# A change to a kernel

A Trainium2 kernel in raw Bass. Each change is traced through the code before it is run; then its result is given, and at the end why.

## The inputs

From the reference program:

~~~python
kernel_name = 'mk_adaln_ffn_d1_seqx_r4_1ecc4f'
~~~

The reference program's inputs, by name, type and shape:

~~~text
x: float32 [8, 256, 1024]
itok_B_2_6: int32 [8]
L0_cond_W_gate: float32 [2752, 1024]
L0_cond_W_up: float32 [2752, 1024]
L0_cond_W_down: float32 [1024, 2752]
L0_cond_A_gate: float32 [1, 16, 16, 1024]
L0_cond_B_gate: float32 [1, 16, 2752, 16]
L0_cond_A_up: float32 [1, 16, 16, 1024]
L0_cond_B_up: float32 [1, 16, 2752, 16]
L0_cond_A_down: float32 [1, 16, 16, 2752]
L0_cond_B_down: float32 [1, 16, 1024, 16]
L0_ffn_W_gate: float32 [1024, 8]
L0_ffn_b_gate: float32 [8]
L0_ffn_W_e: float32 [8, 1024, 1024]
L0_ffn_b_e: float32 [8, 1024]
~~~

## The kernel

This version passes the check below. Parts that the changes do not touch are left out, as marked.

~~~python
from contextlib import ExitStack
import concourse.bass as bass
from concourse import mybir
F32 = mybir.dt.float32
F32R = mybir.dt.float32r
BF16 = mybir.dt.bfloat16
I32 = mybir.dt.int32
U32 = mybir.dt.uint32
ALU = mybir.AluOpType
ACT = mybir.ActivationFunctionType
AX = mybir.AxisListType
T = 2048
H = 1024
F = 2752
NG = 4
NC = 22
NU = 65
S2 = 43
NE = 8
NB = 39
NBP = 40
RW = 3
XAT = [S2 + 4, S2 + 7, S2 + 10, S2 + 13]
class Jobs:
    def __init__(self):
        self.jobs = []
    def add(self, key, fn, *args):
        self.jobs.append((key, len(self.jobs), fn, args))
    def run(self, eng):
        for _, _, fn, args in sorted(self.jobs, key=lambda j: j[:2]):
            fn(eng, *args)
def unit_gate(g, c):
    return g * NU + 2 * c
def unit_up(g, c):
    return g * NU + (2 * c + 1 if c < NC - 1 else 2 * c)
def unit_down(g, h, j):
    return g * NU + S2 + 11 * h + j
def piece_list():
    out = [("x", 0, i) for i in range(4)]
    for g in range(NG):
        for n in range(NU):
            if g + 1 < NG and n in XAT:
                out.append(("x", g + 1, XAT.index(n)))
            out.append(("w", g, n))
    for e in range(NE):
        for k in range(8):
            out.append(("e", e, k))
    return out
def build(nc, xp, xn, wp, agu, bgu, bdn, itok, wgt, bg, we, be, cst_f, cst_i, ident_d, ut_d, out):
    pieces = piece_list()
    at = {p: i for i, p in enumerate(pieces)}
    NW = len(pieces) - 64
    ctx = ExitStack()
    with ctx:
        def sb(name, shape, dt):
            return ctx.enter_context(nc.sbuf_tensor(name, shape, dt))
        def sem(name):
            return ctx.enter_context(nc.semaphore(name))
        XO, AO = 0, 8192
        BO = AO + 21 * 1024 + 512
        LO = BO + 2 * 512
        LA = 38 * 32 + 96
        RN = LO + 2 * LA
        R = sb("R", [128, RN], F32R)
        ring = sb("ring", [128, RW * 2048], F32R)
        TT = sb("TT", [96, 3, 512], F32R)
        raw = sb("raw", [128, RW, 1024], F32)
        braw = sb("braw", [96, 2, 512], F32)
        araw = sb("araw", [128, 2, 608], F32)
        ybuf = sb("ybuf", [128, 4, 1024], F32)
        sbuf2 = sb("sbuf2", [128, 4, 512], F32)
        ytp = sb("ytp", [128, 1024], F32)
        ident = sb("ident", [128, 128], F32)
# ... lines 74 to 76 left out
        wg_s = sb("wg_s", [128, 8, 8], F32)
        bg_s = sb("bg_s", [128, 8], F32)
        Lg = sb("Lg", [128, 16, 8], F32)
# ... lines 80 to 88 left out
        meta = sb("meta", [128, 128], I32)
# ... lines 90 to 92 left out
        PS = ctx.enter_context(nc.psum_tensor("PS", [128, 8, 512], F32))
        def x_t(part, k):
            return R[:, XO + part * 4096 + k * 512: XO + part * 4096 + (k + 1) * 512]
        def act_t(c, part):
            o = AO + c * 1024 + part * 512
            return R[:, o:o + 512]
        def b_t(slot):
            return R[0:96, BO + slot * 512: BO + (slot + 1) * 512]
        def a_t(b):
            return R[:, LO + b * LA: LO + (b + 1) * LA]
        def ring_t(n, part):
            o = (n % RW) * 2048 + part * 1024
            return ring[:, o:o + 1024]
        def s_w_t(e, k, part):
            o = (e % 2) * 16384 + k * 2048 + part * 1024
            return R[:, o:o + 1024]
        s_c = sem("s_c")
        s_cb = sem("s_cb")
        s_init = sem("s_init")
        s_idx = sem("s_idx")
        s_raw = [sem(f"s_raw{i}") for i in range(RW)]
        s_hi, s_lo = sem("s_hi"), sem("s_lo")
        s_pe = sem("s_pe")
# ... lines 116 to 122 left out
        s_ya, s_yd = sem("s_ya"), sem("s_yd")
        s_yst = sem("s_yst")
        s_lt, s_lc, s_lg, s_L = sem("s_lt"), sem("s_lc"), sem("s_lg"), sem("s_L")
# ... lines 126 to 134 left out
        y_d = nc.dram_tensor("y_scratch", (T, H), F32).ap()
# ... lines 136 to 148 left out
        def _(sp):
            def load(i):
                kind, a, b = pieces[i]
                if i >= RW:
                    sp.wait_ge(s_lo, i - RW + 1)
                if kind == "x":
                    src = xp[a * 4 + b]
                elif kind == "w":
                    src = wp[b]
                else:
                    src = we[a, b]
                sp.dma_start(raw[:, i % RW, :], src).then_inc(s_raw[i % RW], 16)
            sp.dma_start(raw[:, 0, :], xp[0]).then_inc(s_raw[0], 16)
            sp.dma_start(lorai[:, :], itok.partition_broadcast(128)).then_inc(s_c, 16)
            sp.dma_start(ci[:, :], cst_i).then_inc(s_c, 16)
            for i in range(1, RW):
                load(i)
            for dst, src in ((ident[:, :], ident_d), (ut[:, :], ut_d), (cf[:, :], cst_f), (wg_s[:, :, :], wgt),
                             (bg_s[:, :], bg.partition_broadcast(128))):
                sp.dma_start(dst, src).then_inc(s_cb, 16)
            for i in range(RW, len(pieces)):
                load(i)
        pool = Jobs()
        def ioa(ap):
            return bass.IndirectOffsetOnAxis(ap=ap, axis=0)
        def gather_a(e, g):
            if g == 0:
                e.wait_ge(s_idx, 3)
            else:
                e.wait_ge(s_ll, 2 * g)
            for b in range(2):
                e.indirect_dma_start(out=araw[:, b, :], out_offset=None, in_=agu,
                                     in_offset=ioa(idx_a[:, 2 * g + b:2 * g + b + 1])).then_inc(s_ar, 16)
        def gather_b(e, g, i):
            n = g * 26 + i
            if n >= 2:
                e.wait_ge(s_bl, n - 1)
            if i < NC:
                for b in range(2):
                    e.indirect_dma_start(out=braw[:, n % 2, b * 256:(b + 1) * 256], out_offset=None, in_=bgu,
                                         in_offset=ioa(idx_b[0:96, 2 * g + b, i:i + 1])).then_inc(s_braw[n % 2], 16)
            else:
                h, b = divmod(i - NC, 2)
                e.indirect_dma_start(out=braw[:, n % 2, :], out_offset=None, in_=bdn,
                                     in_offset=ioa(idx_d[0:96, 2 * g + b, h:h + 1])).then_inc(s_braw[n % 2], 16)
        def braw_value(n):
            return 16 * sum(2 if m % 26 < NC else 1 for m in range(n % 2, n + 1, 2))
        def b_use(g, i):
            if i < NC:
                return unit_up(g, i)
            return unit_down(g, (i - NC) // 2, 10)
        def store_y(e, g):
            e.wait_ge(s_ya, 4 * (g + 1))
            e.wait_ge(s_yd, 4 * (g + 1))
            e.dma_start(y_d[g * 512:(g + 1) * 512, :].rearrange("(t p) n -> p t n", p=128),
                        ybuf[:, :, :]).then_inc(s_yst, 16)
        def copy_x(e, g):
            e.dma_start(out[g * 512:(g + 1) * 512, :], xn[g * 512:(g + 1) * 512, :]).then_inc(s_x0, 16)
            if g == 0:
                e.dma_start(out[T:T + 128, :], xn[0:128, :]).then_inc(s_x0, 16)
        for g in range(NG):
            pool.add(g * NU - 30, gather_a, g)
            for i in range(26):
                n = g * 26 + i
                p2 = n - 2
                pool.add(b_use(p2 // 26, p2 % 26) - 6 if n >= 2 else -20, gather_b, g, i)
            pool.add(g * NU + 10, lambda e, g=g: (e.wait_ge(s_pe, g * NU + 6), copy_x(e, g)))
            pool.add(g * NU + NU - 0.5, store_y, g)
        def gather_y(e, b):
            if b == 0:
                e.wait_ge(s_yst, 16 * NG)
                e.wait_ge(s_pm, 2)
                e.wait_ge(s_x0, 16 * (NG + 1))
                e.wait_ge(s_lt, 16)
            if b >= 3:
                e.wait_ge(s_tp, b - 2)
            e.indirect_dma_start(out=ybuf[:, b % 3, :], out_offset=None, in_=y_d,
                                 in_offset=ioa(gidx[:, b:b + 1])).then_inc(s_gd[b % 3], 16)
        def y_lo(e, b):
            e.wait_ge(s_tc, b + 1)
            e.tensor_tensor(ring_t(b % 2, 1), ytp[:, :], ring_t(b % 2, 0), ALU.subtract).then_inc(s_tlo, 1)
        def scatter(e, b):
            e.wait_ge(s_zr, b + 1)
            if b:
                e.wait_ge(s_sc, 16 * b)
            e.indirect_dma_start(out=out, out_offset=ioa(sidx[:, b:b + 1]),
                                 in_=sbuf2[:, 2 * (b % 2):2 * (b % 2) + 2, :].rearrange("p a n -> p (a n)"),
                                 in_offset=None, compute_op=ALU.add).then_inc(s_sc, 16)
        act = Jobs()
        dve = Jobs()
        def arrived(e, i):
            e.wait_ge(s_raw[i % RW], 16 * (i // RW + 1))
        def piece_dst(i, part):
            kind, a, b = pieces[i]
            if kind == "x":
                o = XO + part * 4096 + b * 1024
                return R[:, o:o + 1024]
            return ring_t(a * NU + b, part)
        def split_hi(e, i):
            kind, a, b = pieces[i]
            arrived(e, i)
            if kind == "w":
                n = a * NU + b
                if n >= RW:
                    e.wait_ge(s_pe, n - RW + 1)
            elif a > 0:
                e.wait_ge(s_pe, (a - 1) * NU + S2)
            e.activation(piece_dst(i, 0), raw[:, i % RW, :], ACT.Copy).then_inc(s_hi, 1)
        def split_lo(e, i):
            e.wait_ge(s_hi, i + 1)
            e.tensor_tensor(piece_dst(i, 1), raw[:, i % RW, :], piece_dst(i, 0), ALU.subtract).then_inc(s_lo, 1)
        for i, (kind, a, b) in enumerate(pieces[:NW]):
            if kind == "w":
                key = a * NU + b - RW
            else:
                key = -5 + i * 0.01 if a == 0 else (a - 1) * NU + XAT[b] - RW - 0.1
            if kind == "w" and a == 0 and b < RW:
                key = -3 + b * 0.1
            act.add(key + 0.5, split_hi, i)
            dve.add(key + 0.55, split_lo, i)
        def grp(ap, off):
            return ap[:, 0:38 * 32].rearrange("p (q m) -> p q m", m=32)[:, :, off:off + 16]
        def a_hi(e, g):
            e.wait_ge(s_ar, 32 * (g + 1))
            e.wait_ge(s_init, 1)
            if g:
                e.wait_ge(s_pe, unit_down(g - 1, 0, 1) + 1)
            for b in range(2):
                e.activation(grp(a_t(b), 0), araw[:, b, :].rearrange("p (q m) -> p q m", m=16),
                             ACT.Copy).then_inc(s_lh, 1)
        def a_lo(e, g):
            for b in range(2):
                e.wait_ge(s_lh, 2 * g + b + 1)
                e.tensor_tensor(grp(a_t(b), 16), araw[:, b, :].rearrange("p (q m) -> p q m", m=16),
                                grp(a_t(b), 0), ALU.subtract).then_inc(s_ll, 1)
        def b_hi(e, n):
            e.wait_ge(s_braw[n % 2], braw_value(n))
            if n >= 2:
                e.wait_ge(s_pe, b_use((n - 2) // 26, (n - 2) % 26) + 1)
            e.activation(b_t(n % 2), braw[:, n % 2, :], ACT.Copy).then_inc(s_bh, 1)
        def b_lo(e, n):
            e.wait_ge(s_bh, n + 1)
            m = b_t(n % 2)[32:64, :]
            e.tensor_tensor(m, braw[32:64, n % 2, :], m, ALU.subtract).then_inc(s_bl, 1)
        def t_hi(e, g):
            e.wait_ge(s_t, 2 * g + 1)
            for q in range(2):
                for r in range(2):
                    e.activation(TT[32 * r:32 * r + 32, q, :], PS[32 * q:32 * q + 32, 2, :], ACT.Copy,
                                 scale=0.5).then_inc(s_th, 1)
        def t_lo(e, g):
            e.wait_ge(s_th, 6 * g + 4)
            for q in range(2):
                e.scalar_tensor_tensor(out=TT[64:96, q, :], in0=PS[32 * q:32 * q + 32, 2, :], scalar=0.5,
                                       in1=TT[0:32, q, :], op0=ALU.mult, op1=ALU.subtract).then_inc(s_tl, 1)
        def td_hi(e, g):
            e.wait_ge(s_t, 2 * g + 2)
            for r in range(2):
                e.activation(TT[32 * r:32 * r + 32, 2, :], PS[0:32, 4, :], ACT.Copy, scale=0.5).then_inc(s_th, 1)
        def td_lo(e, g):
            e.wait_ge(s_th, 6 * g + 6)
            e.scalar_tensor_tensor(out=TT[64:96, 2, :], in0=PS[0:32, 4, :], scalar=0.5, in1=TT[0:32, 2, :],
                                   op0=ALU.mult, op1=ALU.subtract).then_inc(s_tl, 1)
        def silu(e, g, c):
            n = g * NC + c
            e.wait_ge(s_pe, unit_gate(g, c) + 1)
            if n >= 2:
                e.wait_ge(s_a, n - 1)
            bank = 2 * (c % 2)
            if c < NC - 1:
                e.activation(sbuf2[:, c % 2, :], PS[:, bank, :], ACT.Silu).then_inc(s_silu, 1)
            else:
                e.wait_ge(s_act, n)
                e.activation(sbuf2[0:64, c % 2, :], PS[0:64, bank, :], ACT.Silu).then_inc(s_silu, 1)
                e.activation(sbuf2[0:64, 2, :], PS[64:128, bank, :], ACT.Copy).then_inc(s_u21, 1)
        def gated(e, g, c):
            n = g * NC + c
# ... lines 326 to 328 left out
            if c < NC - 1:
                e.wait_ge(s_pe, unit_up(g, c) + 1)
                e.tensor_tensor(sbuf2[:, 2 + c % 2, :], sbuf2[:, c % 2, :], PS[:, 2 * (c % 2) + 1, :],
                                ALU.mult).then_inc(s_a, 1)
            else:
                e.wait_ge(s_u21, g + 1)
                e.tensor_tensor(sbuf2[0:64, 2 + c % 2, :], sbuf2[0:64, c % 2, :], sbuf2[0:64, 2, :],
                                ALU.mult).then_inc(s_a, 1)
        def act_hi(e, g, c):
            n = g * NC + c
            e.wait_ge(s_a, n + 1)
            p = 128 if c < NC - 1 else 64
            e.activation(act_t(c, 0)[0:p, :], sbuf2[0:p, 2 + c % 2, :], ACT.Copy).then_inc(s_ah, 1)
        def act_lo(e, g, c):
            n = g * NC + c
            e.wait_ge(s_ah, n + 1)
            if c < NC - 1:
                dst, p = act_t(c, 1), 128
            else:
                dst, p = act_t(c, 0)[64:128, :], 64
            e.tensor_tensor(dst, sbuf2[0:p, 2 + c % 2, :], act_t(c, 0)[0:p, :], ALU.subtract).then_inc(s_act, 1)
        def y_out(e, g, h, tt, s):
            if tt < 3:
                e.wait_ge(s_z, g * 6 + h * 3 + tt + 1)
            else:
                e.wait_ge(s_pe, unit_down(g, h, 10) + 1)
            if g and h == 0:
                e.wait_ge(s_yst, 16 * g)
                e.wait_ge(s_lt, 4 * g)
            dst = ybuf[:, tt, h * 512:(h + 1) * 512]
            if s is s_ya:
                e.activation(dst, PS[:, 4 * h + tt, :], ACT.Copy).then_inc(s, 1)
            else:
                e.tensor_copy(dst, PS[:, 4 * h + tt, :]).then_inc(s, 1)
        def lt_copy(e, q):
            e.wait_ge(s_lt, q + 1)
            if q:
                e.wait_ge(s_lg, q)
            e.activation(ytp[:, :], PS[:, 5:7, :].rearrange("p a n -> p (a n)"), ACT.Copy).then_inc(s_lc, 1)
        def l_add(e, q):
            e.wait_ge(s_lg, q + 1)
            if q == 0:
                e.wait_ge(s_cb, 80)
            e.tensor_tensor(Lg[:, q, :], PS[:, 7, 0:8], bg_s[:, :], ALU.add).then_inc(s_L, 1)
            e.wait_ge(s_L, 3 * q + 1)
            e.max(mx[:, q, :], Lg[:, q, :]).then_inc(s_L, 1)
            e.wait_ge(s_L, 3 * q + 2)
            e.max_index(mi[:, q, :], mx[:, q, :], Lg[:, q, :]).then_inc(s_L, 1)
        for g in range(NG):
            a_key = -4.9 if g == 0 else unit_down(g - 1, 0, 3)
            act.add(a_key, a_hi, g)
            dve.add(a_key, a_lo, g)
            act.add(g * NU - 0.45, t_hi, g)
            dve.add(g * NU - 0.44, t_lo, g)
            act.add(unit_down(g, 0, 0) + 0.6, td_hi, g)
            dve.add(unit_down(g, 0, 0) + 0.61, td_lo, g)
            for i in range(26):
                n = g * 26 + i
                key = -0.45 + 0.01 * n if n < 2 else b_use((n - 2) // 26, (n - 2) % 26) + 0.7
                act.add(key, b_hi, n)
                dve.add(key + 0.01, b_lo, n)
            for c in range(NC):
                act.add(unit_gate(g, c) + 0.1, silu, g, c)
                dve.add(unit_up(g, c) + 0.2, gated, g, c)
                act.add(unit_up(g, c) + 0.3, act_hi, g, c)
                dve.add(unit_up(g, c) + 0.4, act_lo, g, c)
            for h in range(2):
                for tt in range(4):
                    (dve if tt % 2 else act).add(unit_down(g, h, 10) + 0.2, y_out, g, h, tt, s_yd if tt % 2 else s_ya)
            for tt in range(4):
                q = 4 * g + tt
                key = (g + 1) * NU + 2 * tt + 1 + 0.05
                act.add(key, lt_copy, q)
                dve.add(key + 1, l_add, q)
        bias_raw = araw[:, :, :].rearrange("p b n -> p (b n)")[:, 0:1024]
        bias = R[:, 32768:33792]
        def load_bias(e):
            e.wait_ge(s_ll, 2 * NG)
            e.memset(bias_raw, 0.0).then_inc(s_b0, 1)
            e.wait_ge(s_b0, 1)
            e.dma_start(bias_raw[0:8, :], be).then_inc(s_bd, 16)
            e.dma_start(bias_raw[32:40, :], be).then_inc(s_bd, 16)
        def bias_hi(e):
            e.wait_ge(s_bd, 32)
            e.wait_ge(s_pe, NG * NU)
            e.activation(bias, bias_raw, ACT.Copy).then_inc(s_bias, 1)
        def bias_lo(e):
            e.wait_ge(s_bias, 1)
            e.tensor_tensor(bias[32:64, :], bias_raw[32:64, :], bias[32:64, :], ALU.subtract).then_inc(s_bias, 1)
# ... lines 418 to 420 left out
        def blk_hi(e, b):
            e.wait_ge(s_tp, b + 1)
            if b >= 2:
                e.wait_ge(s_blk, b)
            if b == 0:
                e.wait_ge(s_pm, 2)
                e.wait_ge(s_meta, 1)
            tp = PS[:, 2 * (b % 2):2 * (b % 2) + 2, :].rearrange("p a n -> p (a n)")
            if b:
                e.wait_ge(s_tlo, b)
            e.activation(ytp[:, :], tp, ACT.Copy)
            e.activation(ring_t(b % 2, 0), tp, ACT.Copy).then_inc(s_tc, 1)
        def blk_out(e, b):
            e.wait_ge(s_blk, b + 2)
            if b >= 2:
                e.wait_ge(s_sc, 16 * (b - 1))
            z = PS[:, 4 + 2 * (b % 2):6 + 2 * (b % 2), :]
            e.activation(sbuf2[:, 2 * (b % 2):2 * (b % 2) + 2, :], z, ACT.Relu, scale=0.5).then_inc(s_zr, 1)
# ... lines 439 to 453 left out
        def _(e):
            act.run(e)
            for b in range(NB):
                blk_hi(e, b)
                if b:
                    blk_out(e, b - 1)
            blk_out(e, NB - 1)
        RT = ytp
        OB = ring[:, 0:32 * NBP].rearrange("p (q b) -> p q b", b=NBP)
        OR = ring[:, 32 * NBP:32 * NBP + 4096].rearrange("p (q r) -> p q r", r=128)
        @block.vector
        def _(e):
            n = [0]
            def link(ins):
                n[0] += 1
                ins.then_inc(s_v, 1)
                e.wait_ge(s_v, n[0])
# ... lines 471 to 478 left out
            e.scalar_tensor_tensor(out=idx_d[:, :, :], in0=l3.to_broadcast([128, 8, 2]), scalar=32.0,
                                   in1=cD.rearrange("p (o c) -> p o c", o=1).to_broadcast([128, 8, 2]),
                                   op0=ALU.mult, op1=ALU.add).then_inc(s_idx, 3)
            dve.run(e)
            def bc(ap, shape):
                return ap.to_broadcast(shape)
            idf = RT[:, 0:32].rearrange("p (t s) -> p t s", s=2)
            oh = [RT[:, 32 + 128 * s:160 + 128 * s].rearrange("p (t e) -> p t e", e=8) for s in range(2)]
            e.wait_ge(s_L, 48)
            link(e.tensor_copy(idf, mi[:, :, 0:2]))
            for s in range(2):
# ... lines 490 to 520 left out
            OB4 = OB.rearrange("p (t s) b -> p t (s b)", s=2)
            link(e.tensor_tensor(OB4, OB4, bc(tok1.rearrange("p (t o) -> p t o", o=1), [128, 16, 2 * NBP]), ALU.mult))
            for i in range(4):
                e.tensor_tensor(OR[:, 8 * i:8 * i + 8, :], bc(io128.rearrange("p (o r) -> p o r", o=1), [128, 8, 128]),
                                bc(rf[:, 8 * i:8 * i + 8].rearrange("p (q o) -> p q o", o=1), [128, 8, 128]),
                                ALU.is_equal).then_inc(s_oh, 1)
            eb = RT[:, 672:712]
            cm2 = RT[:, 0:320].rearrange("p (b e) -> p b e", e=8)
            link(e.tensor_tensor(cm2, bc(io40.rearrange("p (b o) -> p b o", o=1), [128, NBP, 8]),
                                 bc(cb.rearrange("p (o e) -> p o e", o=1), [128, NBP, 8]), ALU.is_ge))
            link(e.tensor_reduce(eb, cm2, AX.X, ALU.add))
            link(e.tensor_scalar(eb, eb, 7.0, None, ALU.min))
            link(e.tensor_copy(meta[:, 80:80 + NBP], eb))
            link(e.tensor_scalar(meta[:, 0:NBP], meta[:, 80:80 + NBP], 1, None, ALU.bitwise_and))
            link(e.tensor_scalar(meta[:, NBP:2 * NBP], eb, 8.0, float(NW + 8), ALU.mult, ALU.add))
            link(e.tensor_scalar(meta[:, 120:128], cb, 1.0, None, ALU.add))
            e.tensor_tensor(oE[:, :], eb, ecol.to_broadcast([128, NBP]), ALU.is_equal).then_inc(s_meta, 1)
            e.wait_ge(s_rk, 2)
            pm1, isz = RT[:, 712:752], RT[:, 752:792]
            PM = PS[:, 1, 0:NBP]
            link(e.tensor_scalar(pm1, PM, -1.0, None, ALU.add))
            link(e.tensor_scalar(isz, PM, 0.0, dump, ALU.is_equal, ALU.mult))
            e.tensor_scalar(gidx[:, :], pm1, 0.0, None, ALU.max).then_inc(s_pm, 1)
            e.tensor_tensor(sidx[:, :], pm1, isz, ALU.add).then_inc(s_pm, 1)
            e.wait_ge(s_pe, NG * NU)
            for ex in range(NE):
                if ex >= 2:
                    e.wait_ge(s_blk, e.value_load(meta[0:1, 118 + ex:119 + ex], min_val=1, max_val=NB + 1))
                for k in range(8):
                    i = NW + ex * 8 + k
                    arrived(e, i)
                    link(e.tensor_copy(s_w_t(ex, k, 0), raw[:, i % RW, :]))
                    e.tensor_tensor(s_w_t(ex, k, 1), raw[:, i % RW, :], s_w_t(ex, k, 0), ALU.subtract).then_inc(s_lo, 1)
        @block.tensor
        def _(e):
            def mm3(out_, hi, lo, whi, wlo, start, stop=False):
                e.matmul(out_, hi, whi, start=start, stop=False)
                e.matmul(out_, hi, wlo, start=False, stop=False)
                return e.matmul(out_, lo, whi, start=False, stop=stop)
            def lora_in(g):
                e.wait_ge(s_lo, at[("x", g, 3)] + 1)
                e.wait_ge(s_ll, 2 * g + 2)
                if g:
                    e.wait_ge(s_ya, 4 * g - 2)
                    e.wait_ge(s_yd, 4 * g - 2)
                for b in range(2):
                    for k in range(8):
                        for part in range(2):
                            m = e.matmul(PS[:, 2, b * 256:(b + 1) * 256], a_t(b)[:, k * 64:k * 64 + 128],
                                         x_t(part, k)[:, b * 256:(b + 1) * 256], start=(k == 0 and part == 0),
                                         stop=(k == 7 and part == 1))
                m.then_inc(s_t, 1)
            def lora_out(g, c, bank, q, last):
                n = g * 26 + c
                e.wait_ge(s_bl, n + 1)
                e.wait_ge(s_tl, 3 * g + 2)
                for b in range(2):
                    o = b * 256 + q * 128
                    m = e.matmul(PS[:, bank, b * 256:(b + 1) * 256], b_t(n % 2)[:, o:o + 128],
                                 TT[:, q, b * 256:(b + 1) * 256], start=False, stop=last and b == 1)
                return m
            def first(g, c, q):
                n = g * NU + 2 * c + q
                bank = 2 * (c % 2) + q
                m0 = g * NC + c
                e.wait_ge(s_lo, at[("w", g, 2 * c + q)] + 1)
                if m0 >= 2:
                    if q == 0:
                        e.wait_ge(s_silu, m0 - 1)
                    else:
                        e.wait_ge(s_a, m0 - 1)
                if c % 2 == 0 and g:
                    e.wait_ge(s_u21, g)
                w = [ring_t(n, 0), ring_t(n, 1)]
                for k in range(8):
                    sl = slice(k * 128, (k + 1) * 128)
                    e.matmul(PS[:, bank, :], w[0][:, sl], x_t(0, k), start=(k == 0), stop=False)
                    e.matmul(PS[:, bank, :], w[0][:, sl], x_t(1, k), start=False, stop=False)
                    e.matmul(PS[:, bank, :], w[1][:, sl], x_t(0, k), start=False, stop=False)
                if c == NC - 1:
                    lora_out(g, c, bank, 0, False)
                    lora_out(g, c, bank, 1, True).then_inc(s_pe, 1)
                else:
                    lora_out(g, c, bank, q, True).then_inc(s_pe, 1)
            def lora_down_in(g, c):
                e.wait_ge(s_act, g * NC + c + 1)
                if c == 0 and g:
                    e.wait_ge(s_ya, 4 * g)
                for part in range(2 if c < NC - 1 else 1):
                    for b in range(2):
                        m = e.matmul(PS[:, 4, b * 256:(b + 1) * 256], a_t(b)[:, (16 + c) * 32:(16 + c) * 32 + 128],
                                     act_t(c, part)[:, b * 256:(b + 1) * 256],
                                     start=(c == 0 and part == 0 and b == 0), stop=(c == NC - 1),
                                     skip_group_check=True)
                if c == NC - 1:
                    m.then_inc(s_t, 1)
            def down(g, h, j):
                n = unit_down(g, h, j)
                e.wait_ge(s_lo, at[("w", g, n - g * NU)] + 1)
                e.wait_ge(s_act, g * NC + 2 * j + 2 if h == 0 else g * NC + NC)
                if j == 0 and h == 0:
                    e.wait_ge(s_a, g * NC + NC - 1)
                    e.wait_ge(s_u21, g + 1)
                if j == 0 and h == 1:
                    e.wait_ge(s_tl, 3 * g + 3)
                    if g:
                        e.wait_ge(s_lc, 4 * g)
                        e.wait_ge(s_L, 12 * g)
                w = [ring_t(n, 0), ring_t(n, 1)]
                def part(tt, cc):
                    c = 2 * j + cc
                    o = PS[:, 4 * h + tt, :]
                    ts = slice(tt * 128, (tt + 1) * 128)
                    whi, wlo = (x[:, cc * 512:(cc + 1) * 512] for x in w)
                    if c < NC - 1:
                        return mm3(o, act_t(c, 0)[:, ts], act_t(c, 1)[:, ts], whi, wlo, start=(c == 0))
                    e.matmul(o, act_t(c, 0)[:, ts], whi, start=False, stop=False)
                    return e.matmul(o, act_t(c, 0)[:, ts], wlo, start=False, stop=False)
                if j < 10:
                    for cc in range(2):
                        for tt in range(4):
                            m = part(tt, cc)
                    m.then_inc(s_pe, 1)
                    return
                e.wait_ge(s_tl, 3 * g + 3)
                e.wait_ge(s_bl, g * 26 + NC + 2 * h + 2)
                for tt in range(4):
                    part(tt, 0)
                    part(tt, 1)
                    nb_ = g * 26 + NC + 2 * h + tt // 2
                    e.matmul(PS[:, 4 * h + tt, :], TT[:, 2, tt * 128:(tt + 1) * 128], b_t(nb_ % 2),
                             start=False, stop=True).then_inc(s_z if tt < 3 else s_pe, 1)
            def logit_turn(q):
                g = q // 4
                if q % 4 == 0:
                    e.wait_ge(s_ya, 4 * (g + 1))
                    e.wait_ge(s_yd, 4 * (g + 1))
                if q == 0:
                    e.wait_ge(s_cb, 80)
                if q:
                    e.wait_ge(s_lc, q)
                for k in range(8):
                    m = e.transpose(PS[:, 5 + k // 4, (k % 4) * 128:(k % 4 + 1) * 128],
                                    ybuf[:, q % 4, k * 128:(k + 1) * 128], ident[:, :])
                m.then_inc(s_lt, 1)
            def logit_sum(q):
                e.wait_ge(s_lc, q + 1)
                if q:
                    e.wait_ge(s_L, 3 * q - 2)
                for k in range(8):
                    m = e.matmul(PS[:, 7, 0:8], ytp[:, k * 128:(k + 1) * 128], wg_s[:, k, :],
                                 start=(k == 0), stop=(k == 7))
                m.then_inc(s_lg, 1)
            for g in range(NG):
                lora_in(g)
                for c in range(NC):
                    first(g, c, 0)
                    if g and 1 <= c <= 4:
                        logit_turn(4 * (g - 1) + c - 1)
                    if c:
                        lora_down_in(g, c - 1)
                    if c < NC - 1:
                        first(g, c, 1)
                    if g and 1 <= c <= 4:
                        logit_sum(4 * (g - 1) + c - 1)
                for h in range(2):
                    for j in range(11):
                        down(g, h, j)
                        if h == 0 and j == 0:
                            lora_down_in(g, NC - 1)
            for tt in range(4):
                logit_turn(4 * (NG - 1) + tt)
                logit_sum(4 * (NG - 1) + tt)
            e.wait_ge(s_m, 1)
            rk = PS[:, 0, 0:136].rearrange("p (t e) -> p t e", e=8)
            for t in range(16):
                n_ = 16 - t
                e.matmul(rk[:, t + 1:17, :], ut[:, 128:256],
                         msk[:, t:t + 1, :].to_broadcast([128, n_, 8]), start=(t == 0), stop=False,
                         skip_group_check=True)
            e.matmul(rk[:, 0:16, :], ut[:, 0:128], msk[:, :, :], start=False, stop=True,
                     skip_group_check=True).then_inc(s_rk, 1)
            for q in range(32):
                if q % 8 == 0:
# ... lines 705 to 707 left out
            def turn(b):
                e.wait_ge(s_gd[b % 3], 16 * (b // 3 + 1))
                if b >= 2:
                    e.wait_ge(s_tc, b - 1)
                for k in range(8):
                    m = e.transpose(PS[:, 2 * (b % 2) + k // 4, (k % 4) * 128:(k % 4 + 1) * 128],
                                    ybuf[:, b % 3, k * 128:(k + 1) * 128], ident[:, :])
                    if b == 0 and k == 0:
                        m.then_inc(s_blk, 1)
                m.then_inc(s_tp, 1)
            e.wait_ge(s_meta, 1)
            turn(0)
            e.wait_ge(s_bias, 2)
            for b in range(NB):
                if b + 1 < NB:
                    turn(b + 1)
                side = e.value_load(meta[0:1, b:b + 1], min_val=0, max_val=1)
                ready = e.value_load(meta[0:1, NBP + b:NBP + b + 1], min_val=NW + 8, max_val=NW + 64)
                off = e.snap(side * 16384)
                e.wait_ge(s_tc, b + 1)
                e.wait_ge(s_tlo, b + 1)
                e.wait_ge(s_lo, ready)
                if b >= 2:
                    e.wait_ge(s_zr, b - 1)
# ... lines 732 to 760 left out
def kernel(**inputs):
# ... lines 762 to 766 left out
    A = {k: np.asarray(v) for k, v in inputs.items()}
    x = A["x"].reshape(T, H)
    xp = x.reshape(4, 512, 4, 2, 128).transpose(0, 2, 4, 3, 1).reshape(16, 128, 1024)
    def first(w):
        n = w.shape[0] // 128
        return w.reshape(n, 128, 8, 128).transpose(0, 3, 2, 1).reshape(n, 128, 1024)
    wg, wu, wd = A["L0_cond_W_gate"], A["L0_cond_W_up"], A["L0_cond_W_down"]
    g21, u21 = first(wg[:2688]), first(wu[:2688])
    both = first(np.concatenate([wg[2688:], wu[2688:]], 0))
# ... lines 776 to 792 left out
    cf, ci, ident, ut = tables()
# ... lines 794 to 800 left out
    args = [nc.dram_tensor(f"in_{k}", v.shape, mb.dt.from_np(v.dtype), kind="ExternalInput").ap()
            for k, v in arrays.items()]
    out = nc.dram_tensor("out_0", (T + 128, H), mb.dt.float32, kind="ExternalOutput").ap()
# ... lines 804 to 807 left out
~~~

## The check

Each version is built for the chip and then run in the instruction-level simulator with its race detector on. The run must end, and the outputs must be finite and agree with the reference within bounds. A version can fail by a data race, a semaphore race, a deadlock, NaN or inf, wrong values, a read of memory that it has not written, or a refusal by the build. The simulator fills memory that was never written with NaN and refuses most reads of bytes that still belong to an earlier tile.

## Change 1, to the kernel above

~~~diff
--- before.py
+++ after.py
@@ -21,6 +21,8 @@
 NBP = 40
 RW = 3
 XAT = [S2 + 4, S2 + 7, S2 + 10, S2 + 13]
+EARLY = {(0, 0): S2 + 3, (0, 1): S2 + 5, (0, 2): S2 + 7, (0, 3): S2 + 9, (0, 4): S2 + 15, (0, 5): S2 + 16,
+         (0, 6): S2 + 17, (0, 7): S2 + 18, (1, 0): S2 + 19, (1, 1): S2 + 20, (1, 2): S2 + 21}
 class Jobs:
     def __init__(self):
         self.jobs = []
@@ -36,20 +38,27 @@
 def unit_down(g, h, j):
     return g * NU + S2 + 11 * h + j
 def piece_list():
-    out = [("x", 0, i) for i in range(4)]
+    out = [("w", 0, 0)] + [("x", 0, i) for i in range(4)]
     for g in range(NG):
         for n in range(NU):
             if g + 1 < NG and n in XAT:
                 out.append(("x", g + 1, XAT.index(n)))
-            out.append(("w", g, n))
+            if g == NG - 1:
+                out += [("e", e, k) for e, k in EARLY if EARLY[e, k] == n]
+            if (g, n) != (0, 0):
+                out.append(("w", g, n))
     for e in range(NE):
         for k in range(8):
-            out.append(("e", e, k))
+            if (e, k) not in EARLY:
+                out.append(("e", e, k))
     return out
 def build(nc, xp, xn, wp, agu, bgu, bdn, itok, wgt, bg, we, be, cst_f, cst_i, ident_d, ut_d, out):
     pieces = piece_list()
     at = {p: i for i, p in enumerate(pieces)}
-    NW = len(pieces) - 64
+    LT = [(q, h, h) for q in range(12) for h in range(2)]
+    LT += [(12 + t, 0, t % 2) for t in range(4)] + [(12 + t, 1, t % 2) for t in range(4)]
+    LT_AT = {(q, h): m for m, (q, h, _) in enumerate(LT)}
+    NP = len(pieces)
     ctx = ExitStack()
     with ctx:
         def sb(name, shape, dt):
@@ -158,11 +167,11 @@
                 else:
                     src = we[a, b]
                 sp.dma_start(raw[:, i % RW, :], src).then_inc(s_raw[i % RW], 16)
-            sp.dma_start(raw[:, 0, :], xp[0]).then_inc(s_raw[0], 16)
+            load(0)
+            load(1)
             sp.dma_start(lorai[:, :], itok.partition_broadcast(128)).then_inc(s_c, 16)
             sp.dma_start(ci[:, :], cst_i).then_inc(s_c, 16)
-            for i in range(1, RW):
-                load(i)
+            load(2)
             for dst, src in ((ident[:, :], ident_d), (ut[:, :], ut_d), (cf[:, :], cst_f), (wg_s[:, :, :], wgt),
                              (bg_s[:, :], bg.partition_broadcast(128))):
                 sp.dma_start(dst, src).then_inc(s_cb, 16)
@@ -219,7 +228,7 @@
                 e.wait_ge(s_yst, 16 * NG)
                 e.wait_ge(s_pm, 2)
                 e.wait_ge(s_x0, 16 * (NG + 1))
-                e.wait_ge(s_lt, 16)
+                e.wait_ge(s_lt, 32)
             if b >= 3:
                 e.wait_ge(s_tp, b - 2)
             e.indirect_dma_start(out=ybuf[:, b % 3, :], out_offset=None, in_=y_d,
@@ -243,7 +252,12 @@
             if kind == "x":
                 o = XO + part * 4096 + b * 1024
                 return R[:, o:o + 1024]
+            if kind == "e":
+                return s_w_t(a, b, part)
             return ring_t(a * NU + b, part)
+        def early_after(e, k):
+            j = 8 * e + k - 4
+            return unit_down(NG - 1, 1, j) if j >= 0 else unit_up(NG - 1, NC - 1)
         def split_hi(e, i):
             kind, a, b = pieces[i]
             arrived(e, i)
@@ -251,19 +265,23 @@
                 n = a * NU + b
                 if n >= RW:
                     e.wait_ge(s_pe, n - RW + 1)
+            elif kind == "e":
+                e.wait_ge(s_pe, early_after(a, b) + 1)
             elif a > 0:
                 e.wait_ge(s_pe, (a - 1) * NU + S2)
             e.activation(piece_dst(i, 0), raw[:, i % RW, :], ACT.Copy).then_inc(s_hi, 1)
         def split_lo(e, i):
             e.wait_ge(s_hi, i + 1)
             e.tensor_tensor(piece_dst(i, 1), raw[:, i % RW, :], piece_dst(i, 0), ALU.subtract).then_inc(s_lo, 1)
-        for i, (kind, a, b) in enumerate(pieces[:NW]):
+        for i, (kind, a, b) in enumerate(pieces):
             if kind == "w":
-                key = a * NU + b - RW
+                key = a * NU + b - RW if (a, b) != (0, 0) else -7
+            elif kind == "x":
+                key = -6 + i * 0.01 if a == 0 else (a - 1) * NU + XAT[b] - RW - 0.1
+            elif (a, b) in EARLY:
+                key = (NG - 1) * NU + EARLY[a, b] - RW - 0.1
             else:
-                key = -5 + i * 0.01 if a == 0 else (a - 1) * NU + XAT[b] - RW - 0.1
-            if kind == "w" and a == 0 and b < RW:
-                key = -3 + b * 0.1
+                break
             act.add(key + 0.5, split_hi, i)
             dve.add(key + 0.55, split_lo, i)
         def grp(ap, off):
@@ -354,32 +372,36 @@
                 e.wait_ge(s_pe, unit_down(g, h, 10) + 1)
             if g and h == 0:
                 e.wait_ge(s_yst, 16 * g)
-                e.wait_ge(s_lt, 4 * g)
+                e.wait_ge(s_lt, 8 * g)
             dst = ybuf[:, tt, h * 512:(h + 1) * 512]
             if s is s_ya:
                 e.activation(dst, PS[:, 4 * h + tt, :], ACT.Copy).then_inc(s, 1)
             else:
                 e.tensor_copy(dst, PS[:, 4 * h + tt, :]).then_inc(s, 1)
-        def lt_copy(e, q):
-            e.wait_ge(s_lt, q + 1)
-            if q:
-                e.wait_ge(s_lg, q)
-            e.activation(ytp[:, :], PS[:, 5:7, :].rearrange("p a n -> p (a n)"), ACT.Copy).then_inc(s_lc, 1)
+        def lt_banks(q):
+            return ((5, 6), 7) if q < 12 else ((0, 1), 3)
+        def lt_copy(e, m):
+            q, h, slot = LT[m]
+            e.wait_ge(s_lt, m + 1)
+            if m >= 2:
+                e.wait_ge(s_lg, m - 1)
+            e.activation(ytp[:, slot * 512:(slot + 1) * 512], PS[:, lt_banks(q)[0][slot], :], ACT.Copy).then_inc(s_lc, 1)
         def l_add(e, q):
-            e.wait_ge(s_lg, q + 1)
+            e.wait_ge(s_lg, LT_AT[q, 1] + 1)
             if q == 0:
                 e.wait_ge(s_cb, 80)
-            e.tensor_tensor(Lg[:, q, :], PS[:, 7, 0:8], bg_s[:, :], ALU.add).then_inc(s_L, 1)
+            col = 8 * (q % 4)
+            e.tensor_tensor(Lg[:, q, :], PS[:, lt_banks(q)[1], col:col + 8], bg_s[:, :], ALU.add).then_inc(s_L, 1)
             e.wait_ge(s_L, 3 * q + 1)
             e.max(mx[:, q, :], Lg[:, q, :]).then_inc(s_L, 1)
             e.wait_ge(s_L, 3 * q + 2)
             e.max_index(mi[:, q, :], mx[:, q, :], Lg[:, q, :]).then_inc(s_L, 1)
         for g in range(NG):
-            a_key = -4.9 if g == 0 else unit_down(g - 1, 0, 3)
+            a_key = -4.0 if g == 0 else unit_down(g - 1, 0, 3)
             act.add(a_key, a_hi, g)
             dve.add(a_key, a_lo, g)
-            act.add(g * NU - 0.45, t_hi, g)
-            dve.add(g * NU - 0.44, t_lo, g)
+            act.add(g * NU - 0.25, t_hi, g)
+            dve.add(g * NU - 0.24, t_lo, g)
             act.add(unit_down(g, 0, 0) + 0.6, td_hi, g)
             dve.add(unit_down(g, 0, 0) + 0.61, td_lo, g)
             for i in range(26):
@@ -397,9 +419,14 @@
                     (dve if tt % 2 else act).add(unit_down(g, h, 10) + 0.2, y_out, g, h, tt, s_yd if tt % 2 else s_ya)
             for tt in range(4):
                 q = 4 * g + tt
-                key = (g + 1) * NU + 2 * tt + 1 + 0.05
-                act.add(key, lt_copy, q)
-                dve.add(key + 1, l_add, q)
+                if g < NG - 1:
+                    for h in range(2):
+                        act.add(unit_gate(g + 1, tt + 1) + 0.06, lt_copy, LT_AT[q, h])
+                    dve.add(unit_up(g + 1, tt + 1) + 0.06, l_add, q)
+                else:
+                    act.add(unit_down(g, 1, tt + 1) + 0.06, lt_copy, LT_AT[q, 0])
+                    act.add(unit_down(g, 1, 10) + 0.2, lt_copy, LT_AT[q, 1])
+                    dve.add(unit_down(g, 1, 10) + 0.3, l_add, q)
         bias_raw = araw[:, :, :].rearrange("p b n -> p (b n)")[:, 0:1024]
         bias = R[:, 32768:33792]
         def load_bias(e):
@@ -532,7 +559,7 @@
             link(e.tensor_scalar(eb, eb, 7.0, None, ALU.min))
             link(e.tensor_copy(meta[:, 80:80 + NBP], eb))
             link(e.tensor_scalar(meta[:, 0:NBP], meta[:, 80:80 + NBP], 1, None, ALU.bitwise_and))
-            link(e.tensor_scalar(meta[:, NBP:2 * NBP], eb, 8.0, float(NW + 8), ALU.mult, ALU.add))
+            link(e.tensor_scalar(meta[:, NBP:2 * NBP], eb, 8.0, float(NP - 56), ALU.mult, ALU.add))
             link(e.tensor_scalar(meta[:, 120:128], cb, 1.0, None, ALU.add))
             e.tensor_tensor(oE[:, :], eb, ecol.to_broadcast([128, NBP]), ALU.is_equal).then_inc(s_meta, 1)
             e.wait_ge(s_rk, 2)
@@ -542,12 +569,13 @@
             link(e.tensor_scalar(isz, PM, 0.0, dump, ALU.is_equal, ALU.mult))
             e.tensor_scalar(gidx[:, :], pm1, 0.0, None, ALU.max).then_inc(s_pm, 1)
             e.tensor_tensor(sidx[:, :], pm1, isz, ALU.add).then_inc(s_pm, 1)
-            e.wait_ge(s_pe, NG * NU)
-            for ex in range(NE):
+            for ex in range(1, NE):
                 if ex >= 2:
                     e.wait_ge(s_blk, e.value_load(meta[0:1, 118 + ex:119 + ex], min_val=1, max_val=NB + 1))
                 for k in range(8):
-                    i = NW + ex * 8 + k
+                    if (ex, k) in EARLY:
+                        continue
+                    i = at[("e", ex, k)]
                     arrived(e, i)
                     link(e.tensor_copy(s_w_t(ex, k, 0), raw[:, i % RW, :]))
                     e.tensor_tensor(s_w_t(ex, k, 1), raw[:, i % RW, :], s_w_t(ex, k, 0), ALU.subtract).then_inc(s_lo, 1)
@@ -558,11 +586,7 @@
                 e.matmul(out_, hi, wlo, start=False, stop=False)
                 return e.matmul(out_, lo, whi, start=False, stop=stop)
             def lora_in(g):
-                e.wait_ge(s_lo, at[("x", g, 3)] + 1)
                 e.wait_ge(s_ll, 2 * g + 2)
-                if g:
-                    e.wait_ge(s_ya, 4 * g - 2)
-                    e.wait_ge(s_yd, 4 * g - 2)
                 for b in range(2):
                     for k in range(8):
                         for part in range(2):
@@ -591,15 +615,26 @@
                         e.wait_ge(s_a, m0 - 1)
                 if c % 2 == 0 and g:
                     e.wait_ge(s_u21, g)
+                if c == 0 and g:
+                    e.wait_ge(s_ya, 4 * g - 2)
+                    e.wait_ge(s_yd, 4 * g - 2)
                 w = [ring_t(n, 0), ring_t(n, 1)]
                 for k in range(8):
                     sl = slice(k * 128, (k + 1) * 128)
+                    if c == 0 and q == 0 and k % 2 == 0:
+                        e.wait_ge(s_lo, at[("x", g, k // 2)] + 1)
                     e.matmul(PS[:, bank, :], w[0][:, sl], x_t(0, k), start=(k == 0), stop=False)
                     e.matmul(PS[:, bank, :], w[0][:, sl], x_t(1, k), start=False, stop=False)
                     e.matmul(PS[:, bank, :], w[1][:, sl], x_t(0, k), start=False, stop=False)
                 if c == NC - 1:
                     lora_out(g, c, bank, 0, False)
                     lora_out(g, c, bank, 1, True).then_inc(s_pe, 1)
+                elif c == 0:
+                    if q == 0:
+                        lora_in(g)
+                    else:
+                        lora_out(g, 0, 0, 0, True).then_inc(s_pe, 1)
+                        lora_out(g, 0, 1, 1, True).then_inc(s_pe, 1)
                 else:
                     lora_out(g, c, bank, q, True).then_inc(s_pe, 1)
             def lora_down_in(g, c):
@@ -624,7 +659,7 @@
                 if j == 0 and h == 1:
                     e.wait_ge(s_tl, 3 * g + 3)
                     if g:
-                        e.wait_ge(s_lc, 4 * g)
+                        e.wait_ge(s_lc, 8 * g)
                         e.wait_ge(s_L, 12 * g)
                 w = [ring_t(n, 0), ring_t(n, 1)]
                 def part(tt, cc):
@@ -645,52 +680,73 @@
                 e.wait_ge(s_tl, 3 * g + 3)
                 e.wait_ge(s_bl, g * 26 + NC + 2 * h + 2)
                 for tt in range(4):
+                    if g == NG - 1 and h == 1:
+                        if tt >= 2:
+                            logit_turn(LT_AT[10 + tt, 1])
+                        if tt >= 3:
+                            logit_sum(LT_AT[9 + tt, 1])
                     part(tt, 0)
                     part(tt, 1)
                     nb_ = g * 26 + NC + 2 * h + tt // 2
                     e.matmul(PS[:, 4 * h + tt, :], TT[:, 2, tt * 128:(tt + 1) * 128], b_t(nb_ % 2),
                              start=False, stop=True).then_inc(s_z if tt < 3 else s_pe, 1)
-            def logit_turn(q):
-                g = q // 4
-                if q % 4 == 0:
+            def logit_turn(m):
+                q, h, slot = LT[m]
+                g, tt = q // 4, q % 4
+                if m == 0:
+                    e.wait_ge(s_cb, 80)
+                if m >= 2:
+                    e.wait_ge(s_lc, m - 1)
+                if g < NG - 1:
                     e.wait_ge(s_ya, 4 * (g + 1))
                     e.wait_ge(s_yd, 4 * (g + 1))
-                if q == 0:
-                    e.wait_ge(s_cb, 80)
-                if q:
-                    e.wait_ge(s_lc, q)
-                for k in range(8):
-                    m = e.transpose(PS[:, 5 + k // 4, (k % 4) * 128:(k % 4 + 1) * 128],
-                                    ybuf[:, q % 4, k * 128:(k + 1) * 128], ident[:, :])
-                m.then_inc(s_lt, 1)
-            def logit_sum(q):
-                e.wait_ge(s_lc, q + 1)
-                if q:
+                else:
+                    e.wait_ge(s_yd if tt % 2 else s_ya, 4 * g + 2 * h + tt // 2 + 1)
+                for k in range(4):
+                    i = e.transpose(PS[:, lt_banks(q)[0][slot], k * 128:(k + 1) * 128],
+                                    ybuf[:, tt, h * 512 + k * 128:h * 512 + (k + 1) * 128], ident[:, :])
+                i.then_inc(s_lt, 1)
+            def logit_sum(m):
+                q, h, slot = LT[m]
+                e.wait_ge(s_lc, m + 1)
+                if q and h == 0 and q <= 12:
                     e.wait_ge(s_L, 3 * q - 2)
-                for k in range(8):
-                    m = e.matmul(PS[:, 7, 0:8], ytp[:, k * 128:(k + 1) * 128], wg_s[:, k, :],
-                                 start=(k == 0), stop=(k == 7))
-                m.then_inc(s_lg, 1)
+                col = 8 * (q % 4)
+                for k in range(4):
+                    i = e.matmul(PS[:, lt_banks(q)[1], col:col + 8],
+                                 ytp[:, slot * 512 + k * 128:slot * 512 + (k + 1) * 128], wg_s[:, 4 * h + k, :],
+                                 start=(k == 0 and h == 0 and q <= 12), stop=(k == 3 and h == 1),
+                                 skip_group_check=True)
+                i.then_inc(s_lg, 1)
             for g in range(NG):
-                lora_in(g)
                 for c in range(NC):
                     first(g, c, 0)
                     if g and 1 <= c <= 4:
-                        logit_turn(4 * (g - 1) + c - 1)
+                        for h in range(2):
+                            logit_turn(LT_AT[4 * (g - 1) + c - 1, h])
                     if c:
                         lora_down_in(g, c - 1)
                     if c < NC - 1:
                         first(g, c, 1)
                     if g and 1 <= c <= 4:
-                        logit_sum(4 * (g - 1) + c - 1)
+                        for h in range(2):
+                            logit_sum(LT_AT[4 * (g - 1) + c - 1, h])
                 for h in range(2):
                     for j in range(11):
                         down(g, h, j)
                         if h == 0 and j == 0:
                             lora_down_in(g, NC - 1)
-            for tt in range(4):
-                logit_turn(4 * (NG - 1) + tt)
-                logit_sum(4 * (NG - 1) + tt)
+                        if g == NG - 1 and h == 1:
+                            if 1 <= j <= 4:
+                                logit_turn(LT_AT[11 + j, 0])
+                            if 2 <= j <= 5:
+                                logit_sum(LT_AT[10 + j, 0])
+            last = [LT_AT[12 + t, 1] for t in range(4)]
+            logit_turn(last[2])
+            logit_sum(last[1])
+            logit_turn(last[3])
+            logit_sum(last[2])
+            logit_sum(last[3])
             e.wait_ge(s_m, 1)
             rk = PS[:, 0, 0:136].rearrange("p (t e) -> p t e", e=8)
             for t in range(16):
@@ -722,7 +778,7 @@
                 if b + 1 < NB:
                     turn(b + 1)
                 side = e.value_load(meta[0:1, b:b + 1], min_val=0, max_val=1)
-                ready = e.value_load(meta[0:1, NBP + b:NBP + b + 1], min_val=NW + 8, max_val=NW + 64)
+                ready = e.value_load(meta[0:1, NBP + b:NBP + b + 1], min_val=NP - 56, max_val=NP)
                 off = e.snap(side * 16384)
                 e.wait_ge(s_tc, b + 1)
                 e.wait_ge(s_tlo, b + 1)
~~~

### Trace

**Step 1. Hunks in order.**
- EARLY: 11 expert pieces interleaved into group 3.
- `piece_list`: w(0,0) goes first. LT is a list of 32 half-turns (q, h, slot), and NP replaces NW.
- SP: `load(0)`, `load(1)`, index loads, `load(2)`.
- `gather_y`: `s_lt` 32.
- `piece_dst`, `early_after`, `split_hi`: "e" pieces land in R through `s_w_t`.
- Job keys change. `y_out` waits `s_lt` 8g.
- `lt_banks`, `lt_copy`, `l_add`: banks 5, 6, 7, or 0, 1, 3 for q >= 12, with columns 8*(q%4).
- `meta` ready values use NP-56. The DVE loop starts at ex=1 and its `s_pe` wait is removed.
- PE: `lora_in` moves inside `first(g,0,0)`, and `first(g,0,1)` gives both `s_pe` increments.
- `down`, `logit_turn`, `logit_sum` and the tail are restructured.

**Step 2. Do `s_lo` counts match piece order?** Start: w00 key -6.5, x keys -5.49 to -5.46, w1 -1.5, w2 -0.5, w3 0.5. In group 3, e(0,0) has key 195+43.4 and w46 has 195+43.5. Each early piece precedes the w it is listed before, so both orders agree.

**Step 3. Can the moved `lora_in` deadlock?** `first(g,0,0)` gives no `s_pe`. `first(g,0,1)` needs w1, `s_tl` and `s_bl`. ACT has w2 at -0.5 (g=0), `b_hi` at -0.45, `t_hi` at -0.25, then silu at 0.1 and w3 at 0.5, and only the last two need `s_pe` >= 1. For g >= 1, `b_hi` sits at 65g-0.3, ahead of `t_hi`. No cycle. Bank 2 is written after `e.wait_ge(s_ya, 4 * g - 2)` and its `s_yd` twin, both now in `first`. Bank 2 is reused by `first(g,1,0)` only after `s_tl` was awaited. The x waits at k = 0, 2, 4, 6 cover x pieces 0 to 3, and `lora_in` comes after them.

**Step 4. Do early weights overwrite live data?** e(0,0..3) fill R 0..8192, the x region. They wait `s_pe` >= 195+43, after the last `first`. e(0,4) fills 8192..10240, act chunks 0 and 1, and waits for `unit_down(3,1,0)`+1 = 195+55. Middle: e(1,0) at 16384 holds chunks 8 and 9, j=4, wait 195+59. Last: e(1,2) at 20480 holds chunks 12 and 13, j=6, wait 195+61, key 195+61.4. Each region is released by its last reader. Their ACT keys come after those units can run, since w64 itself needs only 195+62.

**Step 5. Is the removed `e.wait_ge(s_pe, NG * NU)` needed?** The DVE loop follows `e.wait_ge(s_rk, 2)`. The rank matmuls stand after every `down` on PE, whose matmuls complete in program order. OB and OR in `ring` are written after `s_L` 48, which needs the last `logit_sum`. That closes both.

**Step 6. Ready values.** Expert 0 has NP-56, and its last piece (0,7) is complete by `s_lo` = NP-60. Expert 1 has NP-48, exactly after (1,7). Expert 7 has NP. Bounds agree.

**Step 7. Turns and copies.** `turn(m)` waits `s_lc` m-1, so the copy two turns back has emptied the slot, and `lt_copy(m)` waits `s_lg` m-1 for the `ytp` half. Slots alternate through LT: m=23 slot 1, 24 slot 0, 27 slot 1, 28 slot 0. In group 3, m=24 waits `s_ya` 13 (bank 0 drained) and m=25 waits `s_yd` 13 (bank 1 drained). `s_lt` ends at 32.

**Step 8. Is bank 3 drained before `logit_sum(24)`?** No direct wait for `s_yd` 14 precedes it. It follows `down(3,1,2)`, which needs `s_lo` for w56. That split_lo has DVE key 195+53.55, behind `y_out` tt=3 at 195+53.2. The Trainium skill's page "PSUM — Partial Sum Buffer" calls the VectorE queue strict FIFO, and its page on VectorE says an unheld next op may start early, so this rests on the later increment following the earlier read. The whole down unit lies between as well; this is unlikely to be what fails.

**Step 9. Tail cycle?** In `down(3,1,10)`, tt=2 turns m=28 after `s_ya` 15 (needs `s_z` of tt=0). At tt=3, turn 29 needs `s_yd` 15, and sum 28 needs `lt_copy(28)`, which sits behind `y_out` tt=2, whose `s_z` came from the previous trip. No wait points forward.

**Step 10. Accumulation bits.** `start=(k == 0 and h == 0 and q <= 12)`: q=12 clears bank 3's bits. q=13..15 then overwrite columns 8, 16 and 24 on clear bits, and the h=1 sums add. Below 12, each q starts afresh in bank 7, and its two halves run without another start between. Values are right.

**Step 11. Is `l_add` ordered against later sums in the same bank?** For q=1..12 the h=0 sum waits `s_L` 3q-2, so the previous `l_add` has left the bank. For group 3 the h=1 sums are m=28..31, and the condition `if q and h == 0 and q <= 12` skips them all. `l_add(12)` waits `s_lg` 29 and reads `PS[:, 3, 0:8]` on DVE. PE next issues `part(3,..)`, `logit_turn(30)`, then `logit_sum(29)`, writing `PS[:, 3, 8:16]`. That sum waits only `s_lc` 30, an ACT increment. Nothing it awaits follows `l_add(12)`. `turn(30)` waits `s_lc` 29 and `s_ya` 16, and `turn(31)` waits `s_lc` 30 and `s_yd` 16, which stands ahead of `l_add(12)` on DVE.

**Step 12. Do disjoint columns close it?** Bytes differ: 0:8 against 8:16, 16:24 and 24:32. The Trainium skill's page "PSUM — Partial Sum Buffer" says a TensorE write and a VectorE read in one bank and quadrant collide even at disjoint columns, and asks for guarding by bank. `l_add(12)` becomes ready after `y_out` tt=3 at the end of unit 259, the very time sums 29 to 31 run. `l_add(13)` against sums 30 and 31, and `l_add(14)` against sum 31, have the same gap.

**Step 13. Weighing.** Lines for `gated`, the index code and the block tail are partly left out and carry no verdict. Layout, counts, bits and waits otherwise hold. The remaining fault is the unordered bank-3 pair in the tail: PE writes in `logit_sum(29..31)` against DVE reads in `l_add(12..14)`. The forecast is a PSUM bank conflict, reported as a data race. The doubt is whether the detector compares banks or only bytes.

Verdict before the run: it fails with a data race (chance of passing: 42 in 100).

### Result

The version failed with a data race.

~~~text
PsumBankConflict: PSUM bank conflict (core 0): DVE READ(PS) and the earlier PE WRITE(PS) both use PSUM bank 3, partitions 0-31, and nothing orders them: the earlier instruction is PE instruction #7308 and engine DVE is only synchronized with PE instructions through #7300.
Prior Instruction I-14381 :  PE Matmult out=[dt.float32@PS_set+1544:[[4096, 128], [1, 8]]] in=[dt.float32@wg_s_set+56:[[64, 128], [1, 8]], dt.float32@ytp_set+896:[[1024, 128], [1, 128]]] start_tensor_calc=False stop_tensor_calc=True tile_size=(128, 128) tile_position=(0, 0)  update:S[s_lg]++1
Current Instruction I-5486 : DVE TensorTensor wait:S[s_lg]>=29 out=[dt.float32@Lg_set+96:[[128, 128], [1, 8]]] in=[dt.float32@PS_set+1536:[[4096, 128], [1, 8]], dt.float32@bg_s_set:[[8, 128], [1, 8]]] op=AluOpType.add  update:S[s_L]++1
~~~

## Trying a fix

Step 11 found it. PE #7308 is the last matmul of a logit sum writing `PS` column 1544, bank 3 column 8 (q=13); I-5486 is `l_add(12)`, waiting `s_lg` 29 and reading column 1536. Sums 29 to 31 must each await the previous `l_add`: `s_L` 3q-2.

~~~diff
--- before.py
+++ after.py
@@ -710,5 +710,5 @@
                 q, h, slot = LT[m]
                 e.wait_ge(s_lc, m + 1)
-                if q and h == 0 and q <= 12:
+                if q and h == (1 if q > 12 else 0):
                     e.wait_ge(s_L, 3 * q - 2)
                 col = 8 * (q % 4)
~~~

Sums 29, 30 and 31 now wait `s_L` 37, 40 and 43, the counts given by the PSUM reads of `l_add` 12, 13 and 14. Those need only `s_lg` 29, 30 and 31 and the `y_out` jobs released by the last down unit, all earlier on PE, so no cycle forms. Waits up to q=12 are unchanged. The remaining risk is a later fault in the early expert pieces or the block tail that this conflict hid. Chance of passing: 86 in 100.

The patched version passed the check.

The run confirms that the waits on `s_L` 37, 40 and 43 close the bank-3 conflict without a deadlock, and no second fault showed; the patched version was not run on a chip. It cures the fault and gives up the overlap of sums 29 to 31 with the `PS` read of the preceding `l_add`. "must each await" is too strong, since results kept in separate banks would need no such wait. `logit_sum(24)` still lacks a direct wait for `s_yd` 14.

## Why change 1 failed

The rule that decides is that a TensorE write and a VectorE read need an order whenever they share a bank and a quadrant, whatever their columns. It comes from the message and the Trainium skill's page on PSUM. Before the change every `logit_sum` with q above 0 waited `s_L` 3q-2. The change kept that wait only for h=0 and q up to 12, so the h=1 sums of q=13 to 15 wrote bank 3 without waiting for the `l_add` before them. That page measured such pairs raising `PSUM_COLLISION` with wrong data, so a chip is exposed whenever they overlap (not run).

The trace in hindsight. Steps 11 and 12 decided it. The closing doubt, "whether the detector compares banks or only bytes", is settled: banks, per quadrant. The further pairs of step 12, `l_add(13)` and `l_add(14)` against later sums, are not named by the message; the patched version orders sum 30 after the first and sum 31 after both. Step 8's ordering of bank 3 before `logit_sum(24)` drew no report and is unchanged. Step 5 rested partly on left-out lines around the rank matmuls.

To carry over. When several small accumulations are packed into one PSUM bank at separate columns, check each engine's read of one result against every later TensorE write to that bank, and ask which wait orders that pair by bank and quadrant.
